# A change to a kernel

A Trainium2 kernel in raw Bass. Each change is traced through the code before it is run; then its result is given, and at the end why.

## The inputs

From the reference program:

~~~python
kernel_name = 'mk_recurrent_d1_jaxref_r8_c19768'
_drawn_inputs = setup_inputs
def setup_inputs(seed: int=0):
    np.random.seed(seed)
    _w = jnp.asarray
    def _L0_attn_setup():
        import jax, jax.numpy as jnp
        import numpy as np
        B, S, E, H = (2, 256, 256, 16)
        NOPE, ROPE, VD = (128, 64, 128)
        QH = NOPE + ROPE
        LORA = 64
        ROPE_THETA = 10000.0
        EPS = 1e-06
        def _rope(xp, cos, sin):
            d2 = xp.shape[-1] // 2
            x1, x2 = (xp[..., :d2], xp[..., d2:])
            return jnp.concatenate([x1 * cos - x2 * sin, x2 * cos + x1 * sin], axis=-1)
        key = jax.random.key(seed)
        ks = jax.random.split(key, 5)
        sd = lambda n: 1.0 / np.sqrt(n)
        return {'x': jax.random.normal(ks[0], (B, S, E), jnp.float32), 'wq': jax.random.normal(ks[1], (E, H * QH), jnp.float32) * sd(E), 'wkv_a': jax.random.normal(ks[2], (E, LORA + ROPE), jnp.float32) * sd(E), 'wkv_b': jax.random.normal(ks[3], (LORA, H * (NOPE + VD)), jnp.float32) * sd(LORA), 'wo': jax.random.normal(ks[4], (H * VD, E), jnp.float32) * sd(H * VD), 'kv_norm_scale': jnp.ones((LORA,), jnp.float32)}
    _L0_attn_in = _L0_attn_setup()
    def _L0_ffn_setup():
        import jax, jax.numpy as jnp
        import numpy as np
        HIDDEN = 256
        INTER = 704
        B, S = (2, 256)
        def _ternary(key, shape):
            return jax.random.randint(key, shape, -1, 2).astype(jnp.float32)
        key = jax.random.key(seed)
        ks = jax.random.split(key, 7)
        x = jax.random.normal(ks[0], (B, S, HIDDEN), dtype=jnp.float32)
        gate_w = _ternary(ks[1], (INTER, HIDDEN))
        up_w = _ternary(ks[2], (INTER, HIDDEN))
        down_w = _ternary(ks[3], (HIDDEN, INTER))
        gate_s = jax.random.uniform(ks[4], (INTER,), minval=0.01, maxval=0.1, dtype=jnp.float32)
        up_s = jax.random.uniform(ks[5], (INTER,), minval=0.01, maxval=0.1, dtype=jnp.float32)
        down_s = jax.random.uniform(ks[6], (HIDDEN,), minval=0.01, maxval=0.1, dtype=jnp.float32)
        return {'x': x, 'gate_w': gate_w, 'up_w': up_w, 'down_w': down_w, 'gate_s': gate_s, 'up_s': up_s, 'down_s': down_s}
    _L0_ffn_in = _L0_ffn_setup()
    _d = {'L0_attn_x': _L0_attn_in['x'], 'L0_attn_wq': _L0_attn_in['wq'], 'L0_attn_wkv_a': _L0_attn_in['wkv_a'], 'L0_attn_wkv_b': _L0_attn_in['wkv_b'], 'L0_attn_wo': _L0_attn_in['wo'], 'L0_attn_kv_norm_scale': _L0_attn_in['kv_norm_scale'], 'L0_ffn_gate_w': _L0_ffn_in['gate_w'], 'L0_ffn_up_w': _L0_ffn_in['up_w'], 'L0_ffn_down_w': _L0_ffn_in['down_w'], 'L0_ffn_gate_s': _L0_ffn_in['gate_s'], 'L0_ffn_up_s': _L0_ffn_in['up_s'], 'L0_ffn_down_s': _L0_ffn_in['down_s']}
    _x0 = _d['L0_attn_x']
    _d['L0_attn_x'] = jax.random.normal(jax.random.fold_in(jax.random.key(seed), 1), (1, 2048, 256), dtype=_x0.dtype)
    del _x0
    return _d
def setup_inputs(seed=0):
    import zlib
    import numpy as np
    out = dict(_drawn_inputs(seed))
    spreads = {'L0_attn_kv_norm_scale': (1.0, 0.6)}
    factors = {'L0_ffn_up_s': 2.809}
    for name, (base, spread) in spreads.items():
        noise = np.random.default_rng([zlib.crc32(name.encode()), seed]).standard_normal(out[name].shape)
        drawn = base * np.exp(spread * noise) if base else spread * noise
        out[name] = jnp.asarray(drawn.astype(out[name].dtype))
    for name, factor in factors.items():
        out[name] = (out[name] * factor).astype(out[name].dtype)
    return out
~~~

## The kernel

This version passes the check below. Parts that the changes do not touch are left out, as marked.

~~~python
from contextlib import ExitStack
import concourse.bass as bass
import concourse.mybir as mybir
F32 = mybir.dt.float32
F32R = mybir.dt.float32r
F16 = mybir.dt.float16
BF16 = mybir.dt.bfloat16
ALU = mybir.AluOpType
ACT = mybir.ActivationFunctionType
AX = mybir.AxisListType
P = 128
S, E = 2048, 256
H, NOPE, ROPE, VD, LORA = 16, 128, 64, 128, 64
INTER = 704
# ... lines 15 to 17 left out
NT = S // P
KE = E // P
BANK = 512
BLK = BANK // P
NG = NT // BLK
PAIRS = H // 2
QW = 2 * (NOPE + ROPE)
KVW = 2 * (NOPE + VD)
IT = -(-INTER // P)
SBANKS = 5
NP_RING, PT_RING, TILE_RING = 4, 5, 4
VW = 2 * LORA + 1
TILE_ORDER = [t for k in range(NT // 2) for t in (NT - 1 - k, k)]
CHUNKS = []
# ... lines 32 to 35 left out
NCH = len(CHUNKS)
STEPS = 2 * NCH
# ... lines 38 to 41 left out
def chunk(g):
    g %= STEPS
    t, pos, k0, w, first, last = CHUNKS[g % NCH]
    head = g // NCH
    return head, t, head * NT + pos, k0, w, first, last
class Slots:
    def __init__(self):
        self.kinds, self.counts, self.at = [], [], {}
        self.count = {"ready": 0, "hi": 0, "act": 0, "dve": 0}
    def add(self, name, kind):
        self.count["ready"] += 1
        if kind == "split":
            self.count["hi"] += 1
        self.count["act" if kind == "act" else "dve"] += 1
        self.kinds.append(kind)
        self.counts.append(dict(self.count))
        self.at[name] = len(self.kinds) - 1
class Phase:
    def __init__(self, slots, pool, base, pool_base, pair=None):
        self.slots, self.pool, self.base, self.pool_base, self.pair = slots, pool, base, pool_base, pair
    def of_pair(self, pair):
        base = {k: self.base[k] + pair * self.slots.count[k] for k in self.base}
        return Phase(self.slots, self.pool, base, self.pool_base + pair * len(self.pool.names), pair)
    def after(self, kind, name):
        return self.base[kind] + self.slots.counts[self.slots.at[name]][kind]
    def pool_after(self, name):
        return self.pool_base + self.pool.after[name]
    def end(self, times=1):
        return {k: self.base[k] + times * self.slots.count[k] for k in self.base}
SPLIT, BY_ACT, BY_DVE = "split", "act", "dve"
OUT_JOBS = {1: ("outT3", SPLIT), 3: ("outP3a", BY_DVE), 5: ("outP3b", BY_DVE), 8: ("wvo", SPLIT),
            56: ("outT0", SPLIT), 58: ("outP0a", BY_DVE), 60: ("outP0b", BY_DVE),
            66: ("outT1", SPLIT), 68: ("outP1a", BY_DVE), 70: ("outP1b", BY_DVE),
            75: ("outT2", SPLIT), 77: ("outP2a", BY_DVE), 79: ("outP2b", BY_DVE)}
PREP_JOBS = {11: ("wqT", BY_ACT), 14: ("wkvT", BY_ACT), 16: ("pe0", BY_ACT), 18: ("wabs", SPLIT), 20: ("pe1", BY_ACT),
# ... lines 77 to 95 stand in the diff
    for k in range(KE):
        SETUP.add(("xT", n, k), SPLIT)
for n in range(NG):
    SETUP.add(("kv", n), BY_ACT)
for n in range(NG):
    for side in "BA":
        SETUP.add(("K", n, side), SPLIT)
for name, kind in PREP_FIRST:
# ... lines 104 to 117 stand in the diff
POOL_QB = ["qb_lat_hi", "qb_lat_lo", "qb_pe_hi", "qb_pe_lo"]
POOL_ROPE = [f"rope{n}.{i}" for n in range(NG) for i in range(5)]
POOL_QA = ["qa_lat_hi", "qa_lat_lo", "qa_pe_hi", "qa_pe_lo"]
class Steps:
    def __init__(self, names):
        self.names = names
# ... lines 124 to 130 stand in the diff
        def sem(name):
            return ctx.enter_context(nc.semaphore(name))
        def sb(name, shape, dt=F32, where=ctx):
            return where.enter_context(nc.sbuf_tensor(name, shape, dt))
        xT_hi = sb("xT_hi", [P, KE, S], F32R)
# ... lines 136 to 190 stand in the diff
        wkva_sb = ub("wkva_sb", [P, KE, P])
        wkva_hi = ub("wkva_hi", [P, KE, P], F32R)
        wkva_lo = ub("wkva_lo", [P, KE, P], F32R)
        kraw = ub("kraw", [P, NT, P])
        kcat = ub("kcat", [P, NT, 3 * LORA])
        kn = ub("kn", [P, NT, LORA])
# ... lines 197 to 200 left out
        stat = ub("stat", [P, NT, 6])
        mv = ub("mv", [P, NT, 2])
        var_eps = ub("var_eps", [P, NT])
        minus_half = ub("minus_half", [P, BLK])
        rstd = ub("rstd", [P, NT])
        ss = ub("ss", [P, NT])
# ... lines 207 to 218 stand in the diff
        downT_lo = fb("downT_lo", [P, IT, E], F32R)
# ... lines 220 to 230 stand in the diff
        slot_ps = ctx.enter_context(nc.psum_tensor("slot_ps", [P, 2, BANK], F32))
        o_ps = ctx.enter_context(nc.psum_tensor("o_ps", [P, BANK], F32))
        x_loaded = [sem(f"x_loaded{n}") for n in range(NG)]
        consts_loaded = sem("consts_loaded")
        wq_loaded, wkv_loaded, wo_loaded = sem("wq_loaded"), sem("wkv_loaded"), sem("wo_loaded")
        slot_ready, hi_done = sem("slot_ready"), sem("hi_done")
        act_freed, dve_freed = sem("act_freed"), sem("dve_freed")
        pool_done = sem("pool_done")
        dve_setup = sem("dve_setup")
        xn_done = sem("xn_done")
        kcat_done = sem("kcat_done")
        wkva_done = sem("wkva_done")
        scores_ready = sem("scores_ready")
        part_done = sem("part_done")
        max_ready = sem("max_ready")
        exp_done = sem("exp_done")
        pv_done = sem("pv_done")
        o_copied = sem("o_copied")
# ... lines 249 to 255 stand in the diff
        gated, y_done = sem("gated"), sem("y_done")
        stored = [sem("stored0"), sem("stored1")]
        x_again = sem("x_again")
        setup_ph = Phase(SETUP, POOL_PRO, {"ready": 0, "hi": 0, "act": 0, "dve": 0}, 0)
        loop_ph = Phase(LOOP, POOL_LOOP, setup_ph.end(), len(POOL_PRO.names))
        last_ph = Phase(LAST, POOL_LAST, loop_ph.end(PAIRS - 1),
                        loop_ph.pool_base + (PAIRS - 1) * len(POOL_LOOP.names), PAIRS - 1)
        tail_ph = Phase(TAIL, None, last_ph.end(), 0)
        PARTS = sum(not (c[4] and c[5]) for c in CHUNKS) * 2
        part_of = {}
        for g in range(STEPS):
            first, last = chunk(g)[5:]
# ... lines 268 to 270 left out
        def _(sp):
# ... lines 272 to 282 left out
            def load_wo(pair):
                wov = wo.rearrange("(h d) n -> d h n", d=VD)
                sp.dma_start(wo_sb[:], wov[:, bass.ds(pair * 2, 2), :]).then_inc(wo_loaded, 16)
            load(0)
            load_wo(0)
            with sp.Fori(0, PAIRS - 1) as p:
                ph = loop_ph.of_pair(p)
                sp.wait_ge(slot_ready, ph.base["ready"])
                sp.wait_ge(pool_done, ph.pool_base)
# ... lines 292 to 301 stand in the diff
                sp.dma_start(up_raw[:, w, 0:whole, :], src[0:whole * P, :].rearrange("(t p) e -> p t e", p=P)).then_inc(ffn_loaded, 16)
                sp.dma_start(up_raw[0:rest, w, whole, :], src[whole * P:INTER, :]).then_inc(ffn_loaded, 16)
            for w, src in enumerate((gate_s, up_s)):
                with nc.allow_non_contiguous_dma(reason="scales, one value to a partition"):
                    sp.dma_start(up_scale[:, w, 0:whole], src[0:whole * P].rearrange("(t p) -> p t", p=P)).then_inc(ffn_loaded, 16)
                    sp.dma_start(up_scale[0:rest, w, whole:whole + 1], src[whole * P:INTER].rearrange("(p o) -> p o", o=1)).then_inc(ffn_loaded, 16)
# ... lines 308 to 313 stand in the diff
                sp.wait_ge(y_done, u + 1)
                sp.dma_start(yv[:, 2 * u:2 * u + 2, :], y[:, u % 2]).then_inc(stored[u % 2], 16)
            for done in stored:
                sp.wait_ge(done, 16 * NG)
        @block.tensor
        def _(pe_eng):
            def slot(ph, name):
                i = ph.slots.at[name]
                if i >= 2:
                    freed = "act" if ph.slots.kinds[i - 2] == BY_ACT else "dve"
                    pe_eng.wait_ge(act_freed if freed == "act" else dve_freed,
                                   ph.base[freed] + ph.slots.counts[i - 2][freed])
                elif ph is not setup_ph and i == 0:
                    pe_eng.wait_ge(act_freed, ph.base["act"])
                    pe_eng.wait_ge(dve_freed, ph.base["dve"])
                return slot_ps[:, i % 2, :]
            def exact(out_ap, parts):
                n = 3 * len(parts)
                i = 0
                for a_hi, a_lo, b_hi, b_lo in parts:
                    for a, b in ((a_hi, b_hi), (a_hi, b_lo), (a_lo, b_hi)):
                        last = nc.tensor.matmul(out_ap, a, b, start=(i == 0), stop=(i == n - 1))
# ... lines 336 to 374 left out
            def out_job(ph, name, pair):
                if name == "wvo":
                    ps = slot(ph, name)
                    pe_eng.wait_ge(wo_loaded, 16 * (pair + 1))
                    for h in range(2):
                        last = nc.tensor.matmul(ps[:, 0:E], wvT[:, h, :], wo_sb[:, h, :], start=(h == 0), stop=(h == 1))
                    last.then_inc(slot_ready, 1)
                    return
                q = int(name[4])
                if name.startswith("outT"):
                    ps = slot(ph, name)
                    done = 1 + NT * pair if q == NG - 1 else 1 + NT * pair + NT // 2 + 2 * q + 2
                    pe_eng.wait_ge(norm_done, done)
                    for j in range(BLK):
                        last = nc.tensor.transpose(ps[:, j * P:(j + 1) * P], o_pair[:, TILE_ORDER[4 * q + j], :], ident[:])
                else:
                    half = "ab".index(name[5])
                    ps = slot(ph, name)
                    pe_eng.wait_ge(dve_freed, ph.after("dve", f"outT{q}"))
                    for i, j in enumerate((2 * half + 1, 2 * half)):
                        c = slice(j * P, (j + 1) * P)
                        last = exact(ps[:, i * E:(i + 1) * E], [(oT_hi[:, q % 2, c], oT_lo[:, q % 2, c], wvo_hi[:], wvo_lo[:])])
                last.then_inc(slot_ready, 1)
# ... lines 398 to 409 left out
            def turn(ph, g):
                ps = slot(ph, ("T", g))
                pe_eng.wait_ge(exp_done, ph.pair * STEPS + g + 1)
                for b in range(chunk(g)[4] // P):
                    last = nc.tensor.transpose(ps[:, b * P:(b + 1) * P], prob[:, g % NP_RING, b * P:(b + 1) * P], ident[:])
                last.then_inc(slot_ready, 1)
            def weigh(ph, g):
                _, _, tile_no, k0, w, first, last_chunk = chunk(g)
                pe_eng.wait_ge(dve_freed, ph.after("dve", ("T", g)))
                if g % SBANKS == 0:
                    pe_eng.wait_ge(o_copied, 1 + ph.pair * NT + g // SBANKS)
                c0 = tile_no % 2 * VW
                n = w // P
                for b in range(n):
                    kb = k0 // P + b
                    c = slice(b * P, (b + 1) * P)
                    hi, lo = pT_hi[:, g % PT_RING, c], pT_lo[:, g % PT_RING, c]
# ... lines 427 to 443 stand in the diff
                    weigh(ph, g)
            ph = setup_ph
            pe_eng.wait_ge(pool_done, ph.pool_after("ident"))
            for n in range(NG):
                pe_eng.wait_ge(xn_done, BLK * (n + 1))
                for k in range(KE):
                    ps = slot(ph, ("xT", n, k))
                    for j in range(BLK):
                        last = nc.tensor.transpose(ps[:, j * P:(j + 1) * P], acc[:, BLK * n + j, k * P:(k + 1) * P], ident[:])
                    last.then_inc(slot_ready, 1)
            pe_eng.wait_ge(wkva_done, 2)
            for n in range(NG):
                ps = slot(ph, ("kv", n))
                pe_eng.wait_ge(dve_freed, ph.after("dve", ("xT", n, KE - 1)))
                for j in range(BLK):
                    last = exact(ps[:, j * P:(j + 1) * P], [(*a, wkva_hi[:, k, :], wkva_lo[:, k, :]) for k, a in enumerate(x_tile(BLK * n + j))])
                last.then_inc(slot_ready, 1)
            for n in range(NG):
                for side in "BA":
                    ps = slot(ph, ("K", n, side))
# ... lines 464 to 467 left out
                    for j in range(BLK):
                        last = nc.tensor.transpose(ps[:, j * P:(j + 1) * P], kcat[:, BLK * n + j, c:c + P], ident[:])
                    last.then_inc(slot_ready, 1)
            for name, _ in PREP_FIRST:
                prep_job(ph, name, 1)
            if "pad" in SETUP.at:
                ps = slot(ph, "pad")
                nc.tensor.transpose(ps[:, 0:P], ident[:], ident[:]).then_inc(slot_ready, 1)
# ... lines 476 to 512 stand in the diff
                    u = 2 * n + tp
                    if u >= 2:
                        pe_eng.wait_ge(gate_done, u - 1)
                    for j in range(2):
                        c = slice((2 * tp + j) * P, (2 * tp + j + 1) * P)
                        bank = s_ps[:, SBANKS - 1, :] if u % 2 else o_ps[:, :]
                        last = exact(bank[:, j * E:(j + 1) * E], [
                            (hid_hi[:, n % 2, it, c], hid_lo[:, n % 2, it, c], downT_hi[:, it, :], downT_lo[:, it, :]) for it in range(IT)])
                    last.then_inc(down_ready, 1)
# ... lines 522 to 527 left out
        def _(act):
            def copy(dst, src):
                return nc.scalar.activation(dst, src, ACT.Copy)
            def slot_of(ph, name):
                act.wait_ge(slot_ready, ph.after("ready", name))
                return slot_ps[:, ph.slots.at[name] % 2, :]
            def prep_job(ph, name):
                ps = slot_of(ph, name)
                if name == "wqT":
                    copy(wqT[:].rearrange("p h k e -> p (h k e)"), ps).then_inc(act_freed, 1)
                elif name == "wkvT":
                    blocks = ps.rearrange("p (h v c) -> p h v c", h=2, v=2)
                    copy(wkT[:], blocks[:, :, 0, 0:LORA])
                    copy(wvT[:, 0, 0:LORA], blocks[:, 0, 1, 0:LORA])
                    copy(wvT[:, 1, LORA:P], blocks[:, 1, 1, 0:LORA]).then_inc(act_freed, 1)
                elif name == "wabs":
                    copy(wabs_hi[:].rearrange("p k c -> p (k c)"), ps[:, 0:KE * P]).then_inc(hi_done, 1)
                elif name.startswith("lat"):
                    n = int(name[3:])
                    if ph is not setup_ph:
                        act.wait_ge(pool_done, ph.pool_after("qb_pe_lo"))
                    copy(lat[:, n * BANK:(n + 1) * BANK], ps).then_inc(act_freed, 1)
                elif name.startswith("peT"):
                    n = int(name[3:])
                    if ph is not setup_ph:
                        act.wait_ge(pool_done, ph.pool_after("qb_pe_lo"))
                    copy(pe[:, n * BANK:(n + 1) * BANK], ps).then_inc(act_freed, 1)
                elif name == "pad":
                    copy(spare[:, 0:1], ps[:, 0:1]).then_inc(act_freed, 1)
                else:
                    n = int(name[2:])
                    if n >= 2:
                        act.wait_ge(pool_done, ph.pool_after(f"rope{n - 2}.4"))
                    copy(qtok[:, n % 2].rearrange("p t c -> p (t c)"), ps).then_inc(act_freed, 1)
            def out_job(ph, name):
                if name == "wvo":
                    copy(wvo_hi[:], slot_of(ph, name)[:, 0:E]).then_inc(hi_done, 1)
                elif name.startswith("outT"):
                    copy(oT_hi[:, int(name[4]) % 2, :], slot_of(ph, name)).then_inc(hi_done, 1)
            def exponentials(pair, g):
                _, _, tile_no, _, w, first, _ = chunk(g)
                if first:
                    act.wait_ge(max_ready, (pair + g // STEPS) * 2 * NT + tile_no + 1)
                nc.scalar.activation(prob[:, g % NP_RING, 0:w], s_ps[:, g % SBANKS, 0:w], ACT.Exp,
                                     bias=neg_max[:, tile_no % TILE_RING:tile_no % TILE_RING + 1]).then_inc(exp_done, 1)
            def copy_outputs(ph, r):
                act.wait_ge(pv_done, ph.pair * STEPS + SBANKS * (r + 1))
                copy(o_raw[:, r % 2].rearrange("p t c -> p (t c)"), o_ps[:, 0:2 * VW]).then_inc(o_copied, 1)
# ... lines 576 to 592 stand in the diff
                for k in range(KE):
                    copy(xT_hi[:, k, n * BANK:(n + 1) * BANK], slot_of(ph, ("xT", n, k))).then_inc(hi_done, 1)
            for n in range(NG):
                copy(kraw[:, BLK * n:BLK * n + BLK, :].rearrange("p t c -> p (t c)"), slot_of(ph, ("kv", n))).then_inc(act_freed, 1)
            for n in range(NG):
                for side in "BA":
                    copy(K_hi["AB".index(side)][:, n * BANK:(n + 1) * BANK], slot_of(ph, ("K", n, side))).then_inc(hi_done, 1)
            for name, _ in PREP_FIRST:
                if name == "wabs":
                    pass
                prep_job(ph, name)
            if "pad" in SETUP.at:
                prep_job(ph, "pad")
# ... lines 606 to 621 stand in the diff
                if n >= 2:
                    act.wait_ge(down_ready, 2 * (n - 1))
                copy(hid_hi[:, n % 2, it, :], hid[:, j % 2, :]).then_inc(hid_hi_done, 1)
            def out_gate(u):
# ... lines 626 to 628 left out
                bank = s_ps[:, SBANKS - 1, :] if u % 2 else o_ps[:, :]
                nc.scalar.activation(gate[:, u % 2].rearrange("p t e -> p (t e)"), bank, ACT.Silu).then_inc(gate_done, 1)
            for j in range(NG * IT):
                act.wait_ge(gu_ready, j + 1)
# ... lines 633 to 638 stand in the diff
                    out_gate(2 * (j // IT) - 4)
                    out_gate(2 * (j // IT) - 3)
            hidden_hi(NG * IT - 1)
            for u in range(2 * NG - 4, 2 * NG):
                out_gate(u)
        @block.vector
        def _(dve):
# ... lines 646 to 650 left out
            def lo_of(ph, name, dst, hi, cols=slice(0, BANK)):
                dve.wait_ge(hi_done, ph.after("hi", name))
                ps = slot_ps[:, ph.slots.at[name] % 2, cols]
                nc.vector.tensor_tensor(dst, ps, hi, ALU.subtract).then_inc(dve_freed, 1)
            def f32(ap):
                return ap.bitcast(F32)
            def out_job(ph, name):
                if name == "wvo":
                    lo_of(ph, name, wvo_lo[:], f32(wvo_hi[:]), slice(0, E))
                    return
                q = int(name[4])
                if name.startswith("outT"):
                    lo_of(ph, name, oT_lo[:, q % 2, :], f32(oT_hi[:, q % 2, :]))
                    return
                half = "ab".index(name[5])
                high, low = TILE_ORDER[4 * q + 2 * half:4 * q + 2 * half + 2]
                tiles = acc[:, low:high + 1:high - low, :]
                dve.wait_ge(slot_ready, ph.after("ready", name))
                ps = slot_ps[:, ph.slots.at[name] % 2, :].rearrange("p (t e) -> p t e", t=2)
                nc.vector.tensor_tensor(tiles, ps, tiles, ALU.add).then_inc(dve_freed, 1)
            def row_max(pair, g):
                _, _, tile_no, k0, w, first, last_chunk = chunk(g)
                pair = pair + g // STEPS
# ... lines 674 to 685 left out
            def normalise(ph, r):
                head, high = chunk(SBANKS * r)[:2]
                low = NT - 1 - high
                b = r % 2
                done = ph.pair * NT + r + 1
                dve.wait_ge(o_copied, 1 + done)
                nc.vector.tensor_tensor(o_sum[:, b], o_raw[:, b, :, 0:LORA], o_raw[:, b, :, LORA + 1:VW], ALU.add)
                nc.vector.reciprocal(rinv[:, b, :], o_raw[:, b, :, LORA]).then_inc(summed, 1)
# ... lines 694 to 709 stand in the diff
            def stats(n):
                dve.wait_ge(x_loaded[n], 16)
                for t in range(BLK * n, BLK * n + BLK):
                    last = nc.vector.bn_stats(stat[:, t, :], acc[:, t, :])
                then_wait(last)
                for t in range(BLK * n, BLK * n + BLK):
                    last = nc.vector.bn_aggr(mv[:, t, :], stat[:, t, :])
                then_wait(last)
# ... lines 718 to 745 left out
            def values_and_keys(n):
                tiles = slice(BLK * n, BLK * n + BLK)
# ... lines 748 to 759 left out
            for n in range(NG):
                for side in "BA":
                    c = slice(n * BANK, (n + 1) * BANK)
                    i = "AB".index(side)
                    lo_of(ph, ("K", n, side), K_lo[i][:, c], f32(K_hi[i][:, c]))
            nc.vector.memset(acc[:], 0.0)
            nc.vector.memset(f32(wvo_hi[:]), 0.0)
            nc.vector.memset(f32(wvo_lo[:]), 0.0)
            nc.vector.memset(o_pair[:], 0.0).then_inc(norm_done, 1)
            lo_of(ph, "wabs", wabs_lo[:].rearrange("p k c -> p (k c)"), f32(wabs_hi[:].rearrange("p k c -> p (k c)")), slice(0, KE * P))
# ... lines 770 to 794 stand in the diff
                if u >= 2:
                    dve.wait_ge(stored[u % 2], 16 * (u // 2))
                nc.vector.tensor_tensor(y[:, u % 2], gate[:, u % 2], acc[:, tiles, :], ALU.mult).then_inc(gated, 1)
                dve.wait_ge(gated, u + 1)
                if u == 0:
                    dve.wait_ge(x_again, 16)
                nc.vector.tensor_tensor(y[:, u % 2], y[:, u % 2], x_in[:, tiles, :], ALU.add).then_inc(y_done, 1)
            for j in range(NG * IT):
                dve.wait_ge(silu_done, j + 1)
# ... lines 804 to 809 stand in the diff
            for u in range(2 * NG - 4, 2 * NG):
                finish(u)
        @block.gpsimd
        def _(pool):
            def run(ph, name, issue, *waits):
                value = ph.pool_after(name)
                if ph is not setup_ph or ph.pool.after[name] > 1:
                    pool.wait_ge(pool_done, value - 1)
                for s, v in waits:
                    pool.wait_ge(s, v)
                issue().then_inc(pool_done, 1)
            def tt(dst, a, b, op):
                return lambda: nc.gpsimd.tensor_tensor(dst, a, b, op)
# ... lines 823 to 860 left out
            run(ph, "ident", lambda: nc.gpsimd.affine_select(out=ident[:], in_=ident[:], compare_op=ALU.not_equal, fill=1.0,
                                                             base=0, pattern=[[-1, P]], channel_multiplier=1))
# ... lines 863 to 865 left out
            run(ph, "identb", lambda: nc.gpsimd.tensor_copy(identb[:], ident[:]))
            run(ph, "mask0", lambda: nc.gpsimd.memset(mask[:], 0.0))
            run(ph, "mask", lambda: nc.gpsimd.affine_select(out=mask[:], in_=mask[:], compare_op=ALU.is_ge, fill=MASKED,
                                                            base=0, pattern=[[-1, P]], channel_multiplier=1))
            for n in range(NG):
                c = slice(BLK * n, BLK * n + BLK)
                step = 3 * NG + 1 + 3 * (n + 1) + 2 * max(n - 1, 0)
# ... lines 873 to 879 left out
            with pool.Fori(0, PAIRS - 1) as p:
                ph = loop_ph.of_pair(p)
                split_queries(ph, 1, (scores_ready, p * STEPS + SBANKS), (act_freed, ph.base["act"]))
                weights(ph, p + 2)
                rotate_queries(ph)
# ... lines 885 to 890 stand in the diff
                nc.gpsimd.tensor_tensor(hid_lo[:, n % 2, it, :], hid[:, j % 2, :], hid_hi[:, n % 2, it, :].bitcast(F32), ALU.subtract).then_inc(hid_lo_done, 1)
_INS = ["L0_attn_x", "L0_attn_wq", "L0_attn_wkv_a", "L0_attn_wkv_b", "L0_attn_wo", "L0_attn_kv_norm_scale",
        "L0_ffn_gate_w", "L0_ffn_up_w", "L0_ffn_down_w", "L0_ffn_gate_s", "L0_ffn_up_s", "L0_ffn_down_s"]
def kernel(**inputs):
# ... lines 895 to 914 left out
~~~

## The check

Each version is built for the chip and then run in the instruction-level simulator with its race detector on. The run must end, and the outputs must be finite and agree with the reference within bounds. A version can fail by a data race, a semaphore race, a deadlock, NaN or inf, wrong values, a read of memory that it has not written, or a refusal by the build. The simulator fills memory that was never written with NaN and refuses most reads of bytes that still belong to an earlier tile.

## Change 1, to the kernel above

~~~diff
--- before.py
+++ after.py
@@ -77,19 +77,20 @@
              22: ("lat0", BY_ACT), 24: ("pe2", BY_ACT), 26: ("peT0", BY_ACT), 28: ("lat1", BY_ACT),
              30: ("pe3", BY_ACT), 32: ("peT1", BY_ACT), 34: ("lat2", BY_ACT), 37: ("peT2", BY_ACT),
              39: ("lat3", BY_ACT), 42: ("peT3", BY_ACT)}
+FFN_UP = [(w, k, half) for w in range(2) for k in range(KE) for half in range(2)]
+FFN_DOWN = [(2, i) for i in range(IT // 2)]
+FFN_JOBS = {s: (name, SPLIT) for s, name in zip((40, 42, 44, 46, 48, 50, 52, 54, 62, 64, 72), FFN_UP + FFN_DOWN)}
+LOOP_JOBS, LAST_JOBS = {**OUT_JOBS, **PREP_JOBS}, {**OUT_JOBS, **FFN_JOBS}
 OUT_LAST = [OUT_JOBS[s] for s in (1, 3, 5)]
 PREP_FIRST = [("wqT", BY_ACT), ("pe0", BY_ACT), ("wkvT", BY_ACT), ("pe1", BY_ACT), ("wabs", SPLIT),
               ("pe2", BY_ACT), ("peT0", BY_ACT), ("pe3", BY_ACT), ("lat0", BY_ACT), ("peT1", BY_ACT),
               ("lat1", BY_ACT), ("peT2", BY_ACT), ("lat2", BY_ACT), ("peT3", BY_ACT), ("lat3", BY_ACT)]
-def job_at(step, prep):
-    return OUT_JOBS.get(step) or (PREP_JOBS.get(step) if prep else None)
-def pair_slots(prep):
+def pair_slots(jobs):
     slots = Slots()
     for s in range(STEPS):
         slots.add(("T", s), SPLIT)
-        if job_at(s, prep):
-            slots.add(*job_at(s, prep))
-    assert len(slots.kinds) % 2 == 0 or not prep
+        if s in jobs:
+            slots.add(*jobs[s])
     return slots
 SETUP = Slots()
 for n in range(NG):
@@ -104,14 +105,11 @@
     SETUP.add(name, kind)
 if len(SETUP.kinds) % 2:
     SETUP.add("pad", BY_ACT)
-LOOP, LAST = pair_slots(True), pair_slots(False)
+LOOP, LAST = pair_slots(LOOP_JOBS), pair_slots(LAST_JOBS)
+assert len(LOOP.kinds) % 2 == 0
 TAIL = Slots()
 for name, kind in OUT_LAST:
     TAIL.add(name, kind)
-FFN_UP = [(w, k, half) for w in range(2) for k in range(KE) for half in range(2)]
-FFN_DOWN = [(2, i) for i in range(IT // 2)]
-for name in FFN_UP + FFN_DOWN:
-    TAIL.add(name, SPLIT)
 POOL_SETUP = ["half", "ones", "ident0", "ident"] + [f"rstd{n}" for n in range(NG)] + ["identb", "mask0", "mask"] + [
     x for n in range(NG) for x in [f"rms{n}"] + [f"kr{n}.{i}" for i in range(6)]]
 POOL_W = ["wpe_hi", "wpe_lo", "wkvs"]
@@ -124,7 +122,7 @@
         self.after = {n: i + 1 for i, n in enumerate(names)}
 POOL_PRO = Steps(POOL_SETUP + POOL_W + POOL_ROPE + POOL_QA)
 POOL_LOOP = Steps(POOL_QB + POOL_W + POOL_ROPE + POOL_QA)
-POOL_LAST = Steps(POOL_QB)
+POOL_LAST = Steps(POOL_QB + ["up_zero", "up_scale_zero", "down_zero", "up_scaled0", "up_scaled1", "down_scaled"])
 def mla_gated_ffn_kernel(nc, x, wq, wkv_a, wkv_b, wo, kv_scale, gate_w, up_w, down_w, gate_s, up_s,
                          down_s, cos_in, sin_in, out):
     with ExitStack() as ctx:
@@ -136,55 +134,6 @@
         xT_lo = sb("xT_lo", [P, KE, S], F32R)
         acc = sb("acc", [P, NT, E])
         ident = sb("ident", [P, P])
-        attn = ExitStack()
-        def ab(name, shape, dt=F32):
-            return sb(name, shape, dt, attn)
-        K_hi = [ab(f"K{h}_hi", [P, S], F32R) for h in "AB"]
-        K_lo = [ab(f"K{h}_lo", [P, S], F32R) for h in "AB"]
-        v = ab("v", [P, NT, VW + 1], F16)
-        wq_sb = ab("wq_sb", [P, KE, QW])
-        wpe_hi = ab("wpe_hi", [P, KE, 2, ROPE], F32R)
-        wpe_lo = ab("wpe_lo", [P, KE, 2, ROPE], F32R)
-        wqT = ab("wqT", [P, 2, KE, P])
-        wkv_sb = ab("wkv_sb", [LORA, KVW])
-        wkvs = ab("wkvs", [P, KVW])
-        ones = ab("ones", [P, 1])
-        spare = ab("spare", [P, 2])
-        wkT = ab("wkT", [P, 2, LORA])
-        wvT = ab("wvT", [P, 2, P])
-        wo_sb = ab("wo_sb", [P, 2, E])
-        wabs_hi = ab("wabs_hi", [P, KE, P], F32R)
-        wabs_lo = ab("wabs_lo", [P, KE, P], F32R)
-        wvo_hi = ab("wvo_hi", [P, E], F32R)
-        wvo_lo = ab("wvo_lo", [P, E], F32R)
-        cos_sb = ab("cos_sb", [P, NT, ROPE // 2])
-        sin_sb = ab("sin_sb", [P, NT, ROPE // 2])
-        scale_sb = ab("scale_sb", [LORA, 1])
-        mask = ab("mask", [P, P], BF16)
-        identb = ab("identb", [P, P], BF16)
-        part_max = ab("part_max", [P, TILE_RING, BLK])
-        neg_max = ab("neg_max", [P, TILE_RING])
-        rinv = ab("rinv", [P, 2, 2])
-        late = ExitStack()
-        def lb(name, shape, dt=F32):
-            return sb(name, shape, dt, late)
-        Q_hi = [lb(f"Q{h}_hi", [P, S], F32R) for h in "AB"]
-        Q_lo = [lb(f"Q{h}_lo", [P, S], F32R) for h in "AB"]
-        lat = lb("lat", [P, S])
-        pe = lb("pe", [P, S])
-        prob = lb("prob", [P, NP_RING, BANK])
-        pT_hi = lb("pT_hi", [P, PT_RING, BANK], F16)
-        pT_lo = lb("pT_lo", [P, PT_RING, BANK], F16)
-        o_raw = lb("o_raw", [P, 2, 2, VW])
-        o_sum = lb("o_sum", [P, 2, 2, LORA])
-        o_pair = lb("o_pair", [P, NT, P])
-        oT_hi = lb("oT_hi", [P, 2, BANK], F32R)
-        oT_lo = lb("oT_lo", [P, 2, BANK], F32R)
-        qtok = lb("qtok", [P, 2, BLK, P])
-        qrot = lb("qrot", [P, 2, BLK, P])
-        rope_c = lb("rope_c", [P, BLK, P])
-        rope_s = lb("rope_s", [P, BLK, P])
-        late.close()
         setup = ExitStack()
         def ub(name, shape, dt=F32):
             return sb(name, shape, dt, setup)
@@ -207,12 +156,60 @@
         ms_eps = ub("ms_eps", [P, NT])
         rms = ub("rms", [P, NT])
         setup.close()
+        attn = ExitStack()
+        def ab(name, shape, dt=F32):
+            return sb(name, shape, dt, attn)
+        lat = ab("lat", [P, S])
+        pe = ab("pe", [P, S])
+        qtok = ab("qtok", [P, 2, BLK, P])
+        qrot = ab("qrot", [P, 2, BLK, P])
+        rope_c = ab("rope_c", [P, BLK, P])
+        rope_s = ab("rope_s", [P, BLK, P])
+        QA_hi, QA_lo = ab("QA_hi", [P, S], F32R), ab("QA_lo", [P, S], F32R)
+        wq_sb = ab("wq_sb", [P, KE, QW])
+        wpe_hi = ab("wpe_hi", [P, KE, 2, ROPE], F32R)
+        wpe_lo = ab("wpe_lo", [P, KE, 2, ROPE], F32R)
+        wqT = ab("wqT", [P, 2, KE, P])
+        wkv_sb = ab("wkv_sb", [LORA, KVW])
+        wkvs = ab("wkvs", [P, KVW])
+        wkT = ab("wkT", [P, 2, LORA])
+        QB_hi, QB_lo = ab("QB_hi", [P, S], F32R), ab("QB_lo", [P, S], F32R)
+        Q_hi, Q_lo = [QA_hi, QB_hi], [QA_lo, QB_lo]
+        K_hi = [ab(f"K{h}_hi", [P, S], F32R) for h in "AB"]
+        K_lo = [ab(f"K{h}_lo", [P, S], F32R) for h in "AB"]
+        prob = ab("prob", [P, NP_RING, BANK])
+        pT_hi = ab("pT_hi", [P, PT_RING, BANK], F16)
+        pT_lo = ab("pT_lo", [P, PT_RING, BANK], F16)
+        o_raw = ab("o_raw", [P, 2, 2, VW])
+        o_sum = ab("o_sum", [P, 2, 2, LORA])
+        o_pair = ab("o_pair", [P, NT, P])
+        oT_hi = ab("oT_hi", [P, 2, BANK], F32R)
+        oT_lo = ab("oT_lo", [P, 2, BANK], F32R)
+        v = ab("v", [P, NT, VW + 1], F16)
+        ones = ab("ones", [P, 1])
+        spare = ab("spare", [P, 2])
+        wvT = ab("wvT", [P, 2, P])
+        wo_sb = ab("wo_sb", [P, 2, E])
+        wabs_hi = ab("wabs_hi", [P, KE, P], F32R)
+        wabs_lo = ab("wabs_lo", [P, KE, P], F32R)
+        wvo_hi = ab("wvo_hi", [P, E], F32R)
+        wvo_lo = ab("wvo_lo", [P, E], F32R)
+        cos_sb = ab("cos_sb", [P, NT, ROPE // 2])
+        sin_sb = ab("sin_sb", [P, NT, ROPE // 2])
+        scale_sb = ab("scale_sb", [LORA, 1])
+        mask = ab("mask", [P, P], BF16)
+        identb = ab("identb", [P, P], BF16)
+        part_max = ab("part_max", [P, TILE_RING, BLK])
+        neg_max = ab("neg_max", [P, TILE_RING])
+        rinv = ab("rinv", [P, 2, 2])
         attn.close()
         ffn = ExitStack()
         def fb(name, shape, dt=F32):
             return sb(name, shape, dt, ffn)
         up_raw = fb("up_raw", [P, 2, IT, E])
         down_raw = fb("down_raw", [P, KE, IT * P])
+        up_scale = fb("up_scale", [P, 2, IT])
+        down_scale = fb("down_scale", [P, KE])
         upT_hi = fb("upT_hi", [P, 2, KE, IT * P], F32R)
         upT_lo = fb("upT_lo", [P, 2, KE, IT * P], F32R)
         downT_hi = fb("downT_hi", [P, IT, E], F32R)
@@ -220,11 +217,9 @@
         silu_g = fb("silu_g", [P, 2, BANK])
         hid = fb("hid", [P, 2, BANK])
         hid_hi = fb("hid_hi", [P, 2, IT, BANK], F32R)
+        x_in = fb("x_in", [P, NT, E])
         hid_lo = fb("hid_lo", [P, 2, IT, BANK], F32R)
-        up_scale = fb("up_scale", [P, 2, IT])
-        down_scale = fb("down_scale", [P, KE])
         gate = fb("gate", [P, 2, 2, E])
-        x_in = fb("x_in", [P, NT, E])
         y = fb("y", [P, 2, 2, E])
         ffn.close()
         s_ps = ctx.enter_context(nc.psum_tensor("s_ps", [P, SBANKS, BANK], F32))
@@ -249,7 +244,6 @@
         summed = sem("summed")
         norm_done = sem("norm_done")
         ffn_loaded = sem("ffn_loaded")
-        ffn_zero, ffn_scaled = sem("ffn_zero"), sem("ffn_scaled")
         gu_ready, silu_done, hid_done = sem("gu_ready"), sem("silu_done"), sem("hid_done")
         hid_hi_done, hid_lo_done = sem("hid_hi_done"), sem("hid_lo_done")
         down_ready, gate_done = sem("down_ready"), sem("gate_done")
@@ -292,10 +286,8 @@
                 load(p + 1)
                 sp.wait_ge(slot_ready, ph.after("ready", "wvo"))
                 load_wo(p + 1)
-            sp.wait_ge(slot_ready, tail_ph.after("ready", "outP3b"))
-            sp.wait_ge(ffn_zero, 1)
-            sp.wait_ge(pool_done, last_ph.pool_base + len(POOL_LAST.names))
-            sp.wait_ge(dve_freed, tail_ph.after("dve", "outP3b"))
+            sp.wait_ge(slot_ready, last_ph.base["ready"])
+            sp.wait_ge(pool_done, last_ph.pool_after("down_zero"))
             whole = INTER // P
             rest = INTER - whole * P
             for w, src in enumerate((gate_w, up_w)):
@@ -308,6 +300,7 @@
             sp.dma_start(down_raw[:, :, 0:INTER], down_w.rearrange("(k p) i -> p k i", p=P)).then_inc(ffn_loaded, 16)
             with nc.allow_non_contiguous_dma(reason="scales, one value to a partition"):
                 sp.dma_start(down_scale[:], down_s.rearrange("(k p) -> p k", p=P)).then_inc(ffn_loaded, 16)
+            sp.wait_ge(scores_ready, PAIRS * STEPS)
             sp.dma_start(x_in[:], xv).then_inc(x_again, 16)
             yv = out[0].rearrange("(t p) d -> p t d", p=P)
             for u in range(2 * NG):
@@ -427,17 +420,36 @@
                     nc.tensor.matmul(o_ps[:, c0:c0 + VW], hi, v[:, kb, 0:VW], start=(first and b == 0), stop=False)
                     last = nc.tensor.matmul(o_ps[:, c0:c0 + LORA + 1], lo, v[:, kb, 0:LORA + 1], start=False, stop=(last_chunk and b == n - 1))
                 last.then_inc(pv_done, 1)
-            def pair_program(ph, prep):
+            def ffn_job(ph, name):
+                ps = slot(ph, name)
+                if name == FFN_UP[0]:
+                    pe_eng.wait_ge(pool_done, ph.pool_after("down_scaled"))
+                if name in FFN_UP:
+                    w, k, half = name
+                    for j in range(IT // 2):
+                        last = nc.tensor.transpose(ps[:, j * P:(j + 1) * P], up_raw[:, w, half * (IT // 2) + j, k * P:(k + 1) * P], ident[:])
+                else:
+                    for j in range(2):
+                        for k in range(KE):
+                            c = (2 * name[1] + j) * P
+                            last = nc.tensor.transpose(ps[:, j * E + k * P:j * E + (k + 1) * P], down_raw[:, k, c:c + P], ident[:])
+                last.then_inc(slot_ready, 1)
+            def job(ph, name):
+                if name in FFN_UP + FFN_DOWN:
+                    ffn_job(ph, name)
+                elif name.startswith("out") or name == "wvo":
+                    out_job(ph, name, ph.pair)
+                else:
+                    prep_job(ph, name, ph.pair + 2)
+            def pair_program(ph, jobs, prep):
                 for s in range(STEPS):
                     turn(ph, s)
                     if s + SBANKS < STEPS:
                         scores(s + SBANKS, ph.pool_after("qb_pe_lo"))
                     elif prep:
                         scores(s + SBANKS, ph.pool_after("qa_pe_lo"))
-                    if s in OUT_JOBS:
-                        out_job(ph, OUT_JOBS[s][0], ph.pair)
-                    elif prep and s in PREP_JOBS:
-                        prep_job(ph, PREP_JOBS[s][0], ph.pair + 2)
+                    if s in jobs:
+                        job(ph, jobs[s][0])
                     for g in weigh_at(s):
                         weigh(ph, g)
                 for g in WEIGH_END:
@@ -476,37 +488,24 @@
             for g in range(SBANKS):
                 scores(g, ph.pool_after("qa_pe_lo"))
             with pe_eng.Fori(0, PAIRS - 1) as p:
-                pair_program(loop_ph.of_pair(p), True)
-            pair_program(last_ph, False)
-            for name, _ in OUT_LAST:
-                out_job(tail_ph, name, PAIRS)
+                pair_program(loop_ph.of_pair(p), LOOP_JOBS, True)
+            pair_program(last_ph, LAST_JOBS, False)
             ph = tail_ph
-            pe_eng.wait_ge(ffn_scaled, 4)
-            for w, k, half in FFN_UP:
-                ps = slot(ph, (w, k, half))
-                for j in range(IT // 2):
-                    last = nc.tensor.transpose(ps[:, j * P:(j + 1) * P], up_raw[:, w, half * (IT // 2) + j, k * P:(k + 1) * P], ident[:])
-                last.then_inc(slot_ready, 1)
-            for _, i in FFN_DOWN:
-                ps = slot(ph, (2, i))
-                for j in range(2):
-                    for k in range(KE):
-                        c = (2 * i + j) * P
-                        last = nc.tensor.transpose(ps[:, j * E + k * P:j * E + (k + 1) * P], down_raw[:, k, c:c + P], ident[:])
-                last.then_inc(slot_ready, 1)
             def gate_up(n):
                 for it in range(IT):
                     j = n * IT + it
                     if j >= 2:
                         pe_eng.wait_ge(hid_done, j - 1)
+                    if j == 0:
+                        pe_eng.wait_ge(dve_freed, last_ph.after("dve", FFN_DOWN[-1]))
+                    c = slice(n * BANK, (n + 1) * BANK)
+                    i = slice(it * P, (it + 1) * P)
                     for w in range(2):
-                        if j == 0:
-                            pe_eng.wait_ge(dve_freed, ph.after("dve", FFN_DOWN[-1]))
-                        c = slice(n * BANK, (n + 1) * BANK)
-                        i = slice(it * P, (it + 1) * P)
                         last = exact(s_ps[:, 2 * (j % 2) + w, :], [
                             (upT_hi[:, w, k, i], upT_lo[:, w, k, i], xT_hi[:, k, c], xT_lo[:, k, c]) for k in range(KE)])
                     last.then_inc(gu_ready, 1)
+                    if j < len(OUT_LAST):
+                        out_job(tail_ph, OUT_LAST[j][0], PAIRS)
             def down(n):
                 pe_eng.wait_ge(hid_lo_done, IT * (n + 1))
                 for tp in range(2):
@@ -576,17 +575,33 @@
             def turned_hi(ph, g):
                 w = chunk(g)[4]
                 copy(pT_hi[:, g % PT_RING, 0:w], slot_of(ph, ("T", g))[:, 0:w]).then_inc(hi_done, 1)
-            def pair_program(ph, prep):
+            def ffn_job(ph, name):
+                ps = slot_of(ph, name)
+                if name == FFN_UP[0]:
+                    act.wait_ge(scores_ready, ph.pair * STEPS + NCH)
+                if name in FFN_UP:
+                    w, k, half = name
+                    c = IT // 2 * P
+                    copy(upT_hi[:, w, k, half * c:(half + 1) * c], ps[:, 0:c]).then_inc(hi_done, 1)
+                else:
+                    i = name[1]
+                    copy(downT_hi[:, 2 * i:2 * i + 2, :].rearrange("p t e -> p (t e)"), ps).then_inc(hi_done, 1)
+            def job(ph, name):
+                if name in FFN_UP + FFN_DOWN:
+                    ffn_job(ph, name)
+                elif name.startswith("out") or name == "wvo":
+                    out_job(ph, name)
+                else:
+                    prep_job(ph, name)
+            def pair_program(ph, jobs, prep):
                 for s in range(STEPS):
                     if s + 1 < STEPS or prep:
                         exponentials(ph.pair, s + 1)
                     if s % SBANKS == 3 and s > SBANKS:
                         copy_outputs(ph, s // SBANKS - 1)
                     turned_hi(ph, s)
-                    if s in OUT_JOBS:
-                        out_job(ph, OUT_JOBS[s][0])
-                    elif prep and s in PREP_JOBS:
-                        prep_job(ph, PREP_JOBS[s][0])
+                    if s in jobs:
+                        job(ph, jobs[s][0])
                 copy_outputs(ph, STEPS // SBANKS - 1)
             ph = setup_ph
             for n in range(NG):
@@ -606,16 +621,8 @@
             copy(spare[:, 1:2], ones[:]).then_inc(o_copied, 1)
             exponentials(0, 0)
             with act.Fori(0, PAIRS - 1) as p:
-                pair_program(loop_ph.of_pair(p), True)
-            pair_program(last_ph, False)
-            ph = tail_ph
-            for name, _ in OUT_LAST:
-                out_job(ph, name)
-            for w, k, half in FFN_UP:
-                c = IT // 2 * P
-                copy(upT_hi[:, w, k, half * c:(half + 1) * c], slot_of(ph, (w, k, half))[:, 0:c]).then_inc(hi_done, 1)
-            for _, i in FFN_DOWN:
-                copy(downT_hi[:, 2 * i:2 * i + 2, :].rearrange("p t e -> p (t e)"), slot_of(ph, (2, i))).then_inc(hi_done, 1)
+                pair_program(loop_ph.of_pair(p), LOOP_JOBS, True)
+            pair_program(last_ph, LAST_JOBS, False)
             def hidden_hi(j):
                 n, it = divmod(j, IT)
                 act.wait_ge(hid_done, j + 1)
@@ -633,6 +640,8 @@
                 if j >= 2:
                     act.wait_ge(hid_done, j - 1)
                 nc.scalar.activation(silu_g[:, j % 2, :], s_ps[:, 2 * (j % 2), :], ACT.Silu).then_inc(silu_done, 1)
+                if j < len(OUT_LAST):
+                    out_job(tail_ph, OUT_LAST[j][0])
                 if j >= 1:
                     hidden_hi(j - 1)
                 if j % IT == 3 and j >= 2 * IT:
@@ -694,16 +703,29 @@
                 dve.wait_ge(summed, done)
                 nc.vector.tensor_tensor(o_pair[:, high:(low - 1 if low else None):low - high, head * LORA:(head + 1) * LORA], o_sum[:, b],
                                         rinv[:, b, :].unsqueeze(2).to_broadcast([P, 2, LORA]), ALU.mult).then_inc(norm_done, 1)
-            def pair_program(ph, prep):
+            def ffn_job(ph, name):
+                if name in FFN_UP:
+                    w, k, half = name
+                    c = slice(half * (IT // 2 * P), (half + 1) * (IT // 2 * P))
+                    lo_of(ph, name, upT_lo[:, w, k, c], f32(upT_hi[:, w, k, c]), slice(0, IT // 2 * P))
+                else:
+                    tiles = slice(2 * name[1], 2 * name[1] + 2)
+                    lo_of(ph, name, downT_lo[:, tiles, :].rearrange("p t e -> p (t e)"), f32(downT_hi[:, tiles, :].rearrange("p t e -> p (t e)")))
+            def job(ph, name):
+                if name in FFN_UP + FFN_DOWN:
+                    ffn_job(ph, name)
+                elif name.startswith("out") or name == "wvo":
+                    out_job(ph, name)
+                elif name == "wabs":
+                    lo_of(ph, name, wabs_lo[:].rearrange("p k c -> p (k c)"), f32(wabs_hi[:].rearrange("p k c -> p (k c)")), slice(0, KE * P))
+            def pair_program(ph, jobs, prep):
                 for s in range(STEPS):
+                    w = chunk(s)[4]
+                    lo_of(ph, ("T", s), pT_lo[:, s % PT_RING, 0:w], pT_hi[:, s % PT_RING, 0:w], slice(0, w))
                     if s + SBANKS < STEPS or prep:
                         row_max(ph.pair, s + SBANKS)
-                    w = chunk(s)[4]
-                    lo_of(ph, ("T", s), pT_lo[:, s % PT_RING, 0:w], pT_hi[:, s % PT_RING, 0:w], slice(0, w))
-                    if s in OUT_JOBS:
-                        out_job(ph, OUT_JOBS[s][0])
-                    elif prep and s in PREP_JOBS and PREP_JOBS[s][0] == "wabs":
-                        lo_of(ph, "wabs", wabs_lo[:].rearrange("p k c -> p (k c)"), f32(wabs_hi[:].rearrange("p k c -> p (k c)")), slice(0, KE * P))
+                    if s in jobs:
+                        job(ph, jobs[s][0])
                     if s % SBANKS == 3 and s > SBANKS:
                         normalise(ph, s // SBANKS - 1)
                 normalise(ph, STEPS // SBANKS - 1)
@@ -770,25 +792,8 @@
             for g in range(SBANKS):
                 row_max(0, g)
             with dve.Fori(0, PAIRS - 1) as p:
-                pair_program(loop_ph.of_pair(p), True)
-            pair_program(last_ph, False)
-            ph = tail_ph
-            for name, _ in OUT_LAST:
-                out_job(ph, name)
-            nc.vector.memset(up_raw[:, :, IT - 1, :], 0.0)
-            nc.vector.memset(up_scale[:], 0.0)
-            nc.vector.memset(down_raw[:, :, INTER:IT * P], 0.0).then_inc(ffn_zero, 1)
-            dve.wait_ge(ffn_loaded, 16 * 10)
-            for w in range(2):
-                nc.vector.tensor_tensor(up_raw[:, w], up_raw[:, w], up_scale[:, w, :].unsqueeze(2).to_broadcast([P, IT, E]), ALU.mult).then_inc(ffn_scaled, 1)
-            for k in range(KE):
-                nc.vector.tensor_scalar(down_raw[:, k, :], down_raw[:, k, :], down_scale[:, k:k + 1], None, ALU.mult).then_inc(ffn_scaled, 1)
-            for w, k, half in FFN_UP:
-                c = slice(half * (IT // 2 * P), (half + 1) * (IT // 2 * P))
-                lo_of(ph, (w, k, half), upT_lo[:, w, k, c], f32(upT_hi[:, w, k, c]), slice(0, IT // 2 * P))
-            for _, i in FFN_DOWN:
-                lo_of(ph, (2, i), downT_lo[:, 2 * i:2 * i + 2, :].rearrange("p t e -> p (t e)"),
-                      f32(downT_hi[:, 2 * i:2 * i + 2, :].rearrange("p t e -> p (t e)")))
+                pair_program(loop_ph.of_pair(p), LOOP_JOBS, True)
+            pair_program(last_ph, LAST_JOBS, False)
             def finish(u):
                 tiles = slice(2 * u, 2 * u + 2)
                 dve.wait_ge(gate_done, u + 1)
@@ -804,6 +809,8 @@
                 if j >= 2:
                     dve.wait_ge(hid_lo_done, j - 1)
                 nc.vector.tensor_tensor(hid[:, j % 2, :], s_ps[:, 2 * (j % 2) + 1, :], silu_g[:, j % 2, :], ALU.mult).then_inc(hid_done, 1)
+                if j < len(OUT_LAST):
+                    out_job(tail_ph, OUT_LAST[j][0])
                 if j % IT == 4 and j >= 2 * IT:
                     finish(2 * (j // IT) - 4)
                     finish(2 * (j // IT) - 3)
@@ -885,6 +892,13 @@
                 split_queries(ph, 0, (act_freed, ph.after("act", "lat3")), (act_freed, ph.after("act", "peT3")),
                               (scores_ready, p * STEPS + NCH))
             split_queries(last_ph, 1, (scores_ready, (PAIRS - 1) * STEPS + SBANKS), (act_freed, last_ph.base["act"]))
+            ph = last_ph
+            run(ph, "up_zero", lambda: nc.gpsimd.memset(up_raw[:, :, IT - 1, :], 0.0))
+            run(ph, "up_scale_zero", lambda: nc.gpsimd.memset(up_scale[:], 0.0))
+            run(ph, "down_zero", lambda: nc.gpsimd.memset(down_raw[:, :, INTER:IT * P], 0.0))
+            for w in range(2):
+                run(ph, f"up_scaled{w}", tt(up_raw[:, w], up_raw[:, w], up_scale[:, w, :].unsqueeze(2).to_broadcast([P, IT, E]), ALU.mult), (ffn_loaded, 16 * 10))
+            run(ph, "down_scaled", tt(down_raw[:], down_raw[:], down_scale[:].unsqueeze(2).to_broadcast([P, KE, IT * P]), ALU.mult))
             for j in range(NG * IT):
                 n, it = divmod(j, IT)
                 pool.wait_ge(hid_hi_done, j + 1)
~~~

### Trace

1. Hunks, in diff order.
 - FFN_UP/FFN_DOWN become step jobs: `LAST_JOBS` gains 11 split slots, TAIL shrinks to outT3, outP3a, outP3b.
 - `POOL_LAST` gains six names.
 - SBUF: setup now shares its base with `attn`; `late` merges into `attn` in a new order; ffn is reordered (scales early, `x_in` before `hid_lo`).
 - `ffn_zero`, `ffn_scaled` are removed.
 - SP: the weight loads wait on `last_ph.base["ready"]` and `down_zero`; `x_in` waits on `scores_ready`.
 - PE, Act, DVE: `job` dispatch in `pair_program`; tail out jobs follow gate/up trips j = 0, 1, 2. DVE runs `lo_of(T)` before `row_max`. The DVE tail block goes.
 - Pool: the memsets and scalings after the last query split.

2. Slot bookkeeping. OUT_JOBS ends at 79. With 16 tiles of 1 to 4 chunks, NCH = 4·(1+2+3+4) = 40 and STEPS = 80. LOOP has 80+13+15 = 108 slots, so the assert holds. LAST has 80+13+11 = 104. Steps 40..54, 62, 64, 72 miss every OUT step, and zip pairs 11 with 8+3. Keys `(w,k,half)`, `(2,i)` and `("T",s)` cannot coincide, and tuples are tested before `startswith`. A phase's slot 0 waits for everything freed earlier. Counts agree.

3. Byte map from the common base. attn: lat 0–8192, pe –16384, qtok –20480, qrot –24576, rope_c/rope_s –28672, QA_hi –36864, QA_lo –45056, wq_sb –48128, wpe –50176, wqT –52224, wkv_sb –54272, wkvs –56320, wkT –56832, QB –73216, K –105984, prob –114176, pT –124416, o_raw –126480, o_sum –127504, o_pair –135696, oT_hi –139792, oT_lo –143888, v –148048, the rest –159936. With xT, acc and ident (49664) the peak is 209600, under about 208 KiB. The same buffers were stacked as attn plus late before, so the peak is unchanged.

4. Setup over attn. Visible setup buffers: wkva 3072, kraw 8192, kcat 12288, kn 4096, small ones 848: 28496. Lines 197–200 are left out. Could setup reach `wq_sb` at 45056, which SP loads early? That needs over 16560 bytes in those lines; four [P, NT, 64] fp32 buffers would make 16384. The printed lines show no such reach.
 Below that address, the first prologue write is Act's "pe0" into qtok (over kcat). Its slot_ready comes from PE after every K transpose, and PE's slot wait for pe0 is on the DVE release of ("K",3,"A"), which stands after `values_and_keys` on DVE. Pool's qrot and rope writes follow pe0; lat, pe and QA follow later still. So the kcat, kraw and kn readers are finished.

5. ffn map: up_raw 0–12288, down_raw –18432, scales –18488, upT_hi –30776, upT_lo –43064, downT_hi –49208, downT_lo –55352, silu_g –59448, hid –63544, hid_hi –88120, x_in –104504, hid_lo –129080, gate –133176, y –137272. Alignment padding moves this by a few bytes only.

6. Raw weights over lat, pe, qtok, while attention still runs. Pool's up_zero follows qb_pe_lo through `pool.wait_ge(pool_done, value - 1)`, so the last reads of lat and pe are complete; Act's writes were awaited by `(act_freed, last_ph.base["act"])`. qtok's last reader is Pool's rope. SP waits for `down_zero` before loading, so memset and load do not cross. up_raw takes 4 DMAs, up_scale 4, down 2: 160, matching `16 * 10`. Only the full total is awaited. Rows 64–127 of tile 5 and of the scale column stay zero, not NaN; columns 704–767 of down_raw are zeroed. The Pool operands are SBUF fp32, legal for that engine. This closes.

7. First FFN job, step 40. PE waits for down_scaled (pool_base+10, the tenth name). Does anything in that chain wait on PE steps beyond 40? SP waits for the loop's slots, Pool's qb for scores 565: both earlier. Act then waits for scores_ready 560+40 before writing upT_hi over QA_hi. At step 40 PE has already issued scores up to chunk 45, so it is met, and head 0's reads of QA are over. DVE writes upT_lo only after hi_done from that Act stream. qrot and rope memory were finished with before the last phase. downT lies over QA_lo's tail, free by the same wait as the rest of QA, and over wq_sb, wpe, wqT, wkv_sb and part of wkvs, used only by preparation; load(7) is awaited by weights at p=6 (16·8). No conflict.

8. DVE reordering. Does `lo_of(T,s)` before `row_max(s+5)` starve Act? turned_hi(s) follows exp(s+1). A first chunk s+1 of a four-chunk tile needs row_max(s+4), which DVE issues at step s-1. No cycle. Reuse of pT_lo's ring of 5: hi_done T(s) follows PE's turn(s), which is behind weigh_at(s-1), the point Act's pT_hi write already depends on. Lines 38 to 41, which hold `weigh_at`, are left out, but the bound does not get looser.

9. x_in over K at 88120–104504. `scores_ready` totals 5 + 7·80 + 75 = 640 = PAIRS·STEPS, so the wait is reachable and means every K read is done. prob starts at 105984. Closed by `sp.wait_ge(scores_ready, PAIRS * STEPS)`.

10. Tail interleave. j=0: PE waits for the DVE release of FFN_DOWN[-1] and writes s_ps banks 0 and 1. The last scores there were consumed, since turn(79) waited for exp_done 640 and the maxima precede those. Then outT3 takes slot 0 after all LAST releases and after norm_done 129 = 1+16·8. Act: silu(0), then oT_hi. DVE: hid(0), then oT_lo. j=1: gate/up in banks 2 and 3, outP3a waits outT3's dve_freed, which DVE gives before hid(1). j=2: PE waits hid_done 1, already met, then outP3b. Act does nothing for outP. No cycle.

11. Overwrites in the tail. o_pair is read by outT3 at j=0; hid_lo reaches 127504 only at j=11, through hidden_hi, which Act issues after its outT3 copy. gate comes later. oT slot 1 starts at 137744, above y's end. wvo lies above too. silu_g, hid and hid_hi land on QB and K after gu_ready, so after all scores; hid_lo over prob, pT and o_raw follows hid_done, which follows DVE's last normalise and PE's last weigh.

12. The removed block carried waits. SP's wait on outP3b's dve_freed is gone; does `finish` read acc safely on DVE? The outP3b addition at j=2 precedes hid(3), whose hid_done reaches Act and returns by gate_done before finish(0). `normalise` likewise covers its addition by the next instruction's `summed`. On an in-order VectorE queue this orders it. o_ps: down(0) waits hid_lo_done 6, behind Act's last copy_outputs.

13. Weighing: every wait is reachable, every overlay has an ordered last reader. The riskiest new access is upT written over QA while head 1 runs, closed by `act.wait_ge(scores_ready, ph.pair * STEPS + NCH)`. The remaining doubt is the size of setup in the omitted lines. The forecast is a pass.

Verdict before the run: it passes the check (chance of passing: 82 in 100).

### Result

The version passed the check.

## Why change 1 passed

A near version failed with a data race:

~~~text
RaceCondition: Single-core race (core 0)
WRITE(x_in) without proper synchronization with prior op READ(prob) which is PE instruction #10530, but this WRITE is only synchronized with PE instructions through #10512. The current op is SDMA packets on HWDGE queue of SP (qSPDynamicHW) engines 0,1,2,3,4,5,6,7,8,9,10,11,12,13,14,15 (#42 on engine 0).
Prior Instruction I-3958 :  PE Matmult out=[dt.float32@slot_ps_set+128:[[1024, 128], [1, 128]]] in=[dt.float32@ident_set:[[128, 128], [1, 128]], dt.float32@prob_set+1664:[[2048, 128], [1, 128]]] start_tensor_calc=True stop_tensor_calc=True is_transpose=True tile_size=(128, 128) tile_position=(0, 0) 
[cut]
~~~

From that version to this one:

~~~diff
--- before.py
+++ after.py
@@ -218,6 +218,6 @@
         hid = fb("hid", [P, 2, BANK])
         hid_hi = fb("hid_hi", [P, 2, IT, BANK], F32R)
+        x_in = fb("x_in", [P, NT, E])
         hid_lo = fb("hid_lo", [P, 2, IT, BANK], F32R)
-        x_in = fb("x_in", [P, NT, E])
         gate = fb("gate", [P, 2, 2, E])
         y = fb("y", [P, 2, 2, E])
~~~

The most fragile spot is `x_in`, which SP loads while the last pair is still finishing. Its last gate, after those of the weight loads, is `sp.wait_ge(scores_ready, PAIRS * STEPS)`, that is 640. That count shows every scores matmul done, so the K buffers are dead. It says nothing of the transposes that still read `prob` in `turn`.

The line that keeps it right is the placement `x_in = fb("x_in", [P, NT, E])` before `hid_lo`. Counted from the common base, `x_in` is then 88120 to 104504. K occupies 73216 to 105984 and `prob` begins at 105984.

In the near version `x_in` follows `hid_lo`, at 112696 to 129080. `prob` ends at 114176, so its ring slot 3 (112128 to 114176) is hit. The message names exactly this pair: WRITE(x_in) on SP's queue against READ(prob) by PE #10530, while SP is synchronized only through #10512. The offset `prob_set+1664` is element 3·512+128, block 1 of slot 3, from byte 112640 to 113152. That block reaches past 112696. The chunk is likely 75 (75 = 4·18 + 3): PE issues `scores` of chunk 79, which makes the count 640, at step 74, the next `turn` is that of chunk 75, and #10530 is only 18 instructions after #10512, too few to reach the `turn` of chunk 79.

The deciding rule, from the message: a DMA's write needs synchronization with the engines' earlier compute reads of those bytes, here PE's read of `prob`. The byte map comes from the code.

The trace in hindsight. The forecast was right. Step 9 decided it: the 640 count (5 + 560 + 75) together with `x_in` ending at 104504, below `prob` at 105984; both recount. Step 13 ranks upT over QA as riskiest, yet the near run puts the fragile point at `x_in`. Among the steps resting on left-out lines: step 2 takes NCH = 40 without the CHUNKS loop, step 4 assumes the size of the unseen setup buffers, step 7 assumes what `weights` waits for, and step 8 leans on `weigh_at`. The pass settles these doubts for the simulator: no conflict from setup over attn or from the pT ring was reported. It proves nothing about the chip, which was not run.

To carry over. When a load is hoisted over memory that is still in use, lay out both allocations in bytes and check that its wait covers the last reader of every buffer under it; here a scores count frees K but not `prob`.
